# A change to a kernel

A Trainium2 kernel in Tile for eight cores. Each change is traced through the code before it is run; then its result is given, and at the end why.

## The reference

~~~python
import numpy as np
import jax
import jax.numpy as jnp
def _softmax(x, axis=-1):
    return jax.nn.softmax(x, axis=axis)
def _gelu(x):
    return jax.nn.gelu(x, approximate=True)
def _silu(x):
    return jax.nn.silu(x)
def _sigmoid(x):
    return jax.nn.sigmoid(x)
def _layernorm(x, axis=-1, eps=1e-05):
    m = jnp.mean(x, axis=axis, keepdims=True)
    v = jnp.var(x, axis=axis, keepdims=True)
    return (x - m) / jnp.sqrt(v + eps)
def _scatter_add(tgt, idx, src, axis=0):
    return tgt.at[idx].add(src)
def _segment_sum(src, seg, n):
    return jax.ops.segment_sum(src, seg, n)
kernel_name = 'mk_adaln_d1_jaxref_r8_d22552'
def setup_float32(seed: int=0):
    np.random.seed(seed)
    _w = jnp.asarray
    def _L0_attn_setup():
        import jax, jax.numpy as jnp
        import numpy as np
        H = 16
        KVH = 4
        D = 128
        HID = 256
        EPS = 1e-06
        GROUPS = H // KVH
        def elu_plus_one(x):
            return jax.nn.elu(x) + 1.0
        def _repeat_kv(x, b, s):
            x = x.reshape(b, s, KVH, 1, D)
            x = jnp.broadcast_to(x, (b, s, KVH, GROUPS, D))
            return x.reshape(b, s, H * D)
        def _split_heads(x, b, s, nh):
            return x.reshape(b, s, nh, D).transpose(0, 2, 1, 3)
        key = jax.random.key(0)
        ks = jax.random.split(key, 8)
        s = 0.02
        return {'hidden_states': jax.random.normal(ks[0], (2, 512, HID), jnp.float32), 'Wq': jax.random.normal(ks[1], (H * D, HID), jnp.float32) * s, 'bq': jnp.zeros((H * D,), jnp.float32), 'Wk': jax.random.normal(ks[2], (KVH * D, HID), jnp.float32) * s, 'bk': jnp.zeros((KVH * D,), jnp.float32), 'Wv': jax.random.normal(ks[3], (KVH * D, HID), jnp.float32) * s, 'bv': jnp.zeros((KVH * D,), jnp.float32), 'Wo': jax.random.normal(ks[4], (HID, H * D), jnp.float32) * s}
    _L0_attn_in = _L0_attn_setup()
    def _L0_ffn_setup():
        import jax, jax.numpy as jnp
        import numpy as np
        TOP_K = 4
        NUM_EXPERTS = 16
        key = jax.random.key(0)
        ks = jax.random.split(key, 6)
        B, S, H, I, E = (2, 128, 256, 224, NUM_EXPERTS)
        return {'x': jax.random.normal(ks[0], (B, S, H), dtype=jnp.float32), 'router_w': jax.random.normal(ks[1], (E, H), dtype=jnp.float32) * 0.02, 'expert_bias': jnp.zeros((E,), dtype=jnp.float32), 'gate_proj': jax.random.normal(ks[2], (E, H, I), dtype=jnp.float32) * 0.02, 'up_proj': jax.random.normal(ks[3], (E, H, I), dtype=jnp.float32) * 0.02, 'down_proj': jax.random.normal(ks[4], (E, I, H), dtype=jnp.float32) * 0.02}
    _L0_ffn_in = _L0_ffn_setup()
    _L0_c = _w((lambda *s: np.random.randn(*s).astype(np.float32) * 0.05)(8, 256))
    _L0_wmod = _w((lambda *s: np.random.randn(*s).astype(np.float32) * 0.05)(256, 6 * 256) * 256 ** (-0.5))
    _d = {'L0_attn_hidden_states': _L0_attn_in['hidden_states'], 'L0_attn_Wq': _L0_attn_in['Wq'], 'L0_attn_bq': _L0_attn_in['bq'], 'L0_attn_Wk': _L0_attn_in['Wk'], 'L0_attn_bk': _L0_attn_in['bk'], 'L0_attn_Wv': _L0_attn_in['Wv'], 'L0_attn_bv': _L0_attn_in['bv'], 'L0_attn_Wo': _L0_attn_in['Wo'], 'L0_ffn_router_w': _L0_ffn_in['router_w'], 'L0_ffn_expert_bias': _L0_ffn_in['expert_bias'], 'L0_ffn_gate_proj': _L0_ffn_in['gate_proj'], 'L0_ffn_up_proj': _L0_ffn_in['up_proj'], 'L0_ffn_down_proj': _L0_ffn_in['down_proj'], 'L0_c': _L0_c, 'L0_wmod': _L0_wmod}
    _x0 = _d['L0_attn_hidden_states']
    _d['L0_attn_hidden_states'] = jax.random.normal(jax.random.fold_in(jax.random.key(0), 1), (8, 256, 256), dtype=_x0.dtype)
    del _x0
    return _d
def reference_float32(L0_attn_hidden_states, L0_attn_Wq, L0_attn_bq, L0_attn_Wk, L0_attn_bk, L0_attn_Wv, L0_attn_bv, L0_attn_Wo, L0_ffn_router_w, L0_ffn_expert_bias, L0_ffn_gate_proj, L0_ffn_up_proj, L0_ffn_down_proj, L0_c, L0_wmod):
    def _L0_attn_ref(hidden_states, Wq, bq, Wk, bk, Wv, bv, Wo):
        import jax, jax.numpy as jnp
        import numpy as np
        H = 16
        KVH = 4
        D = 128
        HID = 256
        EPS = 1e-06
        GROUPS = H // KVH
        def elu_plus_one(x):
            return jax.nn.elu(x) + 1.0
        def _repeat_kv(x, b, s):
            x = x.reshape(b, s, KVH, 1, D)
            x = jnp.broadcast_to(x, (b, s, KVH, GROUPS, D))
            return x.reshape(b, s, H * D)
        def _split_heads(x, b, s, nh):
            return x.reshape(b, s, nh, D).transpose(0, 2, 1, 3)
        b, s, _ = hidden_states.shape
        q = hidden_states @ Wq.T + bq
        k = hidden_states @ Wk.T + bk
        v = hidden_states @ Wv.T + bv
        k = _repeat_kv(k, b, s)
        v = _repeat_kv(v, b, s)
        q = _split_heads(q, b, s, H)
        k = _split_heads(k, b, s, H)
        v = _split_heads(v, b, s, H)
        sq = elu_plus_one(q)
        sk = elu_plus_one(k)
        kv = jnp.einsum('bhsd,bhse->bhde', sk, v)
        qkv = jnp.einsum('bhsd,bhde->bhse', sq, kv)
        k_sum = sk.sum(axis=2)
        norm = jnp.einsum('bhsd,bhd->bhs', sq, k_sum)
        attn = qkv / (norm[..., None] + EPS)
        attn = attn.transpose(0, 2, 1, 3).reshape(b, s, H * D)
        return attn @ Wo.T
    def _L0_ffn_ref(x, router_w, expert_bias, gate_proj, up_proj, down_proj):
        import jax, jax.numpy as jnp
        import numpy as np
        TOP_K = 4
        NUM_EXPERTS = 16
        logits = jnp.einsum('bsh,eh->bse', x, router_w) + expert_bias
        scores = jax.nn.softmax(logits, axis=-1)
        top_w, top_idx = jax.lax.top_k(scores, TOP_K)
        top_w = top_w / jnp.sum(top_w, axis=-1, keepdims=True)
        g = jnp.einsum('bsh,khe->bske', x, gate_proj)
        u = jnp.einsum('bsh,khe->bske', x, up_proj)
        act = jax.nn.silu(g) * u
        out = jnp.einsum('bske,keh->bskh', act, down_proj)
        sel = jnp.take_along_axis(out, top_idx[..., None], axis=2)
        return jnp.sum(sel * top_w[..., None], axis=2)
    x = L0_attn_hidden_states
    mod = (_silu(L0_c) @ L0_wmod).reshape(L0_c.shape[0], 6, 1, -1)
    sa, ca, ga, sb, cb, gb = (mod[:, 0], mod[:, 1], mod[:, 2], mod[:, 3], mod[:, 4], mod[:, 5])
    ga = (2 * (ga >= 0) - 1) * jnp.maximum(jnp.abs(ga), 0.25)
    gb = (2 * (gb >= 0) - 1) * jnp.maximum(jnp.abs(gb), 0.25)
    h = _layernorm(x, axis=-1) * (1 + ca) + sa
    x = x + ga * _L0_attn_ref(h, L0_attn_Wq, L0_attn_bq, L0_attn_Wk, L0_attn_bk, L0_attn_Wv, L0_attn_bv, L0_attn_Wo)
    h = _layernorm(x, axis=-1) * (1 + cb) + sb
    x = x + gb * _L0_ffn_ref(h, L0_ffn_router_w, L0_ffn_expert_bias, L0_ffn_gate_proj, L0_ffn_up_proj, L0_ffn_down_proj)
    return x
_drawn_inputs = setup_float32
def setup_float32(seed=0):
    import zlib
    import numpy as np
    out = dict(_drawn_inputs(seed))
    spreads = {'L0_attn_bq': (0.0, 2.0),
     'L0_attn_bk': (0.0, 2.0),
     'L0_attn_bv': (0.0, 0.392),
     'L0_ffn_expert_bias': (0.0, 0.8)}
    factors = {'L0_attn_Wq': 86.956,
     'L0_attn_Wk': 22.541,
     'L0_attn_Wv': 8.0,
     'L0_ffn_router_w': 8.0,
     'L0_ffn_gate_proj': 8.0,
     'L0_ffn_up_proj': 8.0,
     'L0_ffn_down_proj': 8.0,
     'L0_c': 2.676,
     'L0_wmod': 2.673}
    for name, (base, spread) in spreads.items():
        noise = np.random.default_rng([zlib.crc32(name.encode()), seed]).standard_normal(out[name].shape)
        drawn = base * np.exp(spread * noise) if base else spread * noise
        out[name] = jnp.asarray(drawn.astype(out[name].dtype))
    for name, factor in factors.items():
        out[name] = (out[name] * factor).astype(out[name].dtype)
    return out
def setup_inputs():
    return {k: jnp.asarray(v).astype(jnp.bfloat16) for k, v in setup_float32(0).items()}
def reference(**inputs):
    out = reference_float32(**{k: v.astype(jnp.float32) for k, v in inputs.items()})
    return jax.tree.map(lambda v: v.astype(jnp.bfloat16), out)
~~~

## The kernel

This version passes the check below.

~~~python
import concourse.bass as bass
import concourse.tile as tile
from concourse import mybir
from concourse.masks import make_identity
from concourse.replica_groups import get_cc_xor_peer_info
BF = mybir.dt.bfloat16
F32 = mybir.dt.float32
ALU = mybir.AluOpType
ACT = mybir.ActivationFunctionType
SH = ("core_a", "core_b", "hbm")
H, KVH, D, HID, S = 16, 4, 128, 256, 256
E, I = 16, 224
def input_shard_spec():
    return {
        "L0_attn_hidden_states": (SH, None, None),
        "L0_c": (SH, None),
    }
def kernel(tc, ins, outs):
    nc = tc.nc
    with tc.sbuf_pool(name="const", bufs=1) as cp, \
            tc.sbuf_pool(name="work", bufs=3) as wp, \
            tc.psum_pool(name="ps", bufs=2) as pp, \
            tc.manual_schedule():
        body(tc, nc, ins, outs, cp, wp, pp)
def body(tc, nc, ins, outs, cp, wp, pp):
    x_d = ins["L0_attn_hidden_states"]
    out_d = outs[0]
    def ps(tag, shape=(128, 512), dt=F32):
        return pp.tile(list(shape), dt, tag=tag, name="ps_" + tag, bufs=2)
    rot = [0]
    def nxt(shape=(128, 512), dt=F32):
        rot[0] += 1
        return ps("abr"[(rot[0] - 1) % 3], shape, dt)
    x_sb = cp.tile([128, 2, HID], BF, name="x_sb")
    nc.sync.dma_start(out=x_sb[:], in_=x_d[0].rearrange("(t p) h -> p t h", p=128))
    c_sb = cp.tile([2, 128], BF, name="c_sb")
    nc.scalar.dma_start(out=c_sb[:], in_=ins["L0_c"].rearrange("o (k p) -> (o k) p", p=128))
    wm1 = cp.tile([128, 2, 768], BF, name="wm1")
    wmod_r = ins["L0_wmod"].rearrange("(k p) m -> p k m", p=128)
    nc.sync.dma_start(out=wm1[:, :, 0:512], in_=wmod_r[:, :, 0:512])
    fill = cp.tile([128, 512], BF, name="fill")
    nc.vector.memset(fill[:], 0.0)
    dmo = cp.tile([128, 1], F32, name="dmo")
    nc.scalar.activation(dmo[:], fill[:, 0:1], ACT.Exp)
    bkv = cp.tile([128, 1024], BF, name="bkv")
    nc.gpsimd.memset(bkv[:, 0:512], 0.0)
    for j, nm_ in enumerate(("L0_attn_bk", "L0_attn_bv")):
        nc.scalar.dma_start(out=bkv[0:1, 512 * j:512 * j + 512], in_=ins[nm_].rearrange("(o d) -> o d", o=1))
    bq_r = cp.tile([16, 128], BF, name="bq_r")
    nc.scalar.dma_start(out=bq_r[:], in_=ins["L0_attn_bq"].rearrange("(h p) -> h p", h=16))
    wk = cp.tile([128, 2, 512], BF, name="wk")
    wv = cp.tile([128, 2, 512], BF, name="wv")
    wq = cp.tile([128, 2, 2048], BF, name="wq")
    wo = cp.tile([128, H, HID], BF, name="wo")
    wm2 = cp.tile([128, 2, 768], BF, name="wm2")
    gw = cp.tile([128, 2, E, I], BF, name="gw")
    uw = cp.tile([128, 2, E, I], BF, name="uw")
    dw = cp.tile([128, 28, HID], BF, name="dw")
    rw_r = cp.tile([16, HID], BF, name="rw_r")
    ebb = cp.tile([128, 16], BF, name="ebb")
    nc.sync.dma_start_transpose(out=wk[:], in_=ins["L0_attn_Wk"][:, :])
    nc.sync.dma_start_transpose(out=wv[:], in_=ins["L0_attn_Wv"][:, :])
    def load_q(lo, hi):
        nc.sync.dma_start_transpose(out=wq[:, :, lo:hi], in_=ins["L0_attn_Wq"][lo:hi, :])
    def load_o(i):
        nc.sync.dma_start_transpose(out=wo[:, 8 * i:8 * i + 8, :],
                                    in_=ins["L0_attn_Wo"][:, 1024 * i:1024 * i + 1024])
    load_q(0, 512)
    load_q(512, 1024)
    load_q(1024, 1536)
    load_o(0)
    load_q(1536, 2048)
    load_o(1)
    nc.sync.dma_start(out=wm2[:], in_=wmod_r[:, :, 768:1536])
    dflat = ins["L0_ffn_down_proj"].rearrange("e i h -> (e i) h").rearrange("(q m c) h -> q m c h", q=4, c=7)
    dw_v = dw[:].rearrange("p (q c) h -> p q c h", q=4)
    def load_up(q, w_, nm_):
        es = slice(4 * q, 4 * q + 4)
        src = ins[nm_].rearrange("e (p k) i -> k p e i", k=2)
        for k in range(2):
            nc.sync.dma_start(out=w_[:, k, es, :], in_=src[k, :, es, :])
    def load_gu(q):
        load_up(q, gw, "L0_ffn_gate_proj")
        load_up(q, uw, "L0_ffn_up_proj")
    def load_d(q):
        nc.sync.dma_start(out=dw_v[:, q], in_=dflat[q])
    for q in range(4):
        load_gu(q)
        load_d(q)
    def chunks(w_, q, k):
        v_ = w_[:, k, 4 * q:4 * q + 4, :].rearrange("p e i -> p (e i)")
        return v_.rearrange("p (m c) -> p c m", c=7)
    ident = cp.tile([128, 128], BF, name="ident")
    make_identity(nc, ident[:])
    epst = cp.tile([128, 1], F32, name="epst")
    nc.gpsimd.memset(epst[:], 1e-5)
    mhalf = cp.tile([128, 2], F32, name="mhalf")
    nc.gpsimd.memset(mhalf[:], -0.5)
    ones = cp.tile([128, 256], BF, name="ones")
    nc.gpsimd.memset(ones[:], 1.0)
    every = [cp.tile([128, 8, HID], BF, name=f"every{t}") for t in range(2)]
    nc.vector.memset(every[0][:, 4:8], 0.0)
    nc.gpsimd.memset(every[0][:, 0:4], 0.0)
    def ln_rstd(mv, n, eng=None):
        rs = wp.tile([128, n], F32, name=f"rs{n}")
        ve = wp.tile([128, n], F32, name=f"ve{n}")
        (eng or nc.gpsimd).tensor_scalar(ve[:], mv, 1e-5, None, op0=ALU.add)
        nc.gpsimd.tensor_tensor(rs[:], ve[:], mhalf[:, 0:n], ALU.pow)
        return rs
    def ln_xn(src, mean, rstd):
        xn = wp.tile([128, HID], BF, name="xn")
        nc.vector.tensor_scalar(xn[:], src, mean, rstd, op0=ALU.subtract, op1=ALU.mult)
        return xn
    def ln_T(xn, strided, tps):
        for k in range(2):
            v_ = xn[:].rearrange("p (m k) -> p k m", k=2)[:, k] if strided else xn[:, 128 * k:128 * k + 128]
            nc.tensor.transpose(tps[k][:], v_, ident[:])
    def ln_evac(tps, hT, t, mod):
        tok = slice(128 * t, 128 * t + 128)
        nc.vector.tensor_scalar(hT[0][:, tok], tps[0][:], mod[:, 2:3], mod[:, 0:1], op0=ALU.mult, op1=ALU.add)
        nc.scalar.activation(hT[1][:, tok], tps[1][:], ACT.Identity, bias=mod[:, 1:2], scale=mod[:, 3:4])
    def warm(n, w=512):
        w_ = ps("acc")
        for _ in range(n):
            nc.tensor.matmul(w_[:, 0:w], fill[:, 0:128], fill[:, 0:w], start=True, stop=True)
    warm(9, 256)
    cT = ps("r", (128, 2), BF)
    nc.tensor.transpose(cT[:], c_sb[:], ident[0:2, 0:2])
    warm(4, 256)
    def row_mm(j):
        p = ps("b")
        n = 1 if j else 128
        nc.tensor.matmul(p[:], ones[0:n, 0:128], bkv[0:n, 512 * j:512 * j + 512], start=True, stop=True)
        return p
    bkp = row_mm(0)
    st = wp.tile([128, 2, 6], F32, name="st")
    mvs, rss = [], []
    cm = wp.tile([128, 2], F32, name="cm")
    def ln1_aggr(t):
        mv = wp.tile([128, 2], F32, name="mv")
        nc.vector.bn_aggr(mv[:], st[:, t])
        mvs.append(mv)
        rss.append(ln_rstd(mv[:, 1:2], 1, nc.vector if t else None))
    nc.vector.bn_stats(st[:, 0], x_sb[:, 0, :])
    nc.vector.tensor_scalar(cm[:], cT[:], -80.0, None, op0=ALU.max)
    ln1_aggr(0)
    ec = wp.tile([128, 2], F32, name="ec")
    nc.scalar.activation(ec[:], cm[:], ACT.Exp, scale=-1.0)
    nc.vector.bn_stats(st[:, 1], x_sb[:, 1, :])
    ec1 = wp.tile([128, 2], F32, name="ec1")
    nc.vector.tensor_scalar(ec1[:], ec[:], 1.0, None, op0=ALU.add)
    scu = cp.tile([128, 2], F32, name="scu")
    nc.vector.tensor_copy(scu[:], cT[:])
    rc = cp.tile([128, 2], F32, name="rc")
    nc.vector.reciprocal(rc[:], ec1[:])
    ln1_aggr(1)
    scT = cp.tile([128, 2, 1], BF, name="scT")
    nc.vector.tensor_tensor(scT[:, :, 0], scu[:], rc[:], ALU.mult)
    nc.gpsimd.dma_start(out=wm1[:, :, 512:768], in_=wmod_r[:, :, 512:768])
    nc.gpsimd.memset(every[1][:], 0.0)
    nc.gpsimd.dma_start(out=rw_r[:], in_=ins["L0_ffn_router_w"][:, :])
    nc.gpsimd.dma_start(out=ebb[:], in_=ins["L0_ffn_expert_bias"][:].partition_broadcast(128))
    scL = cp.tile([128, 2, 1], BF, name="scL")
    def gate_cols(x_, n):
        s_ = wp.tile([128, n], F32, name=f"gs{n}")
        nc.gpsimd.tensor_scalar(s_[:], x_[:], 0.0, 2.0, op0=ALU.is_ge, op1=ALU.mult)
        nc.gpsimd.tensor_scalar(s_[:], s_[:], -1.0, None, op0=ALU.add)
        m_ = wp.tile([128, n], F32, name=f"gm{n}")
        nc.gpsimd.tensor_tensor(m_[:], x_[:], s_[:], ALU.mult)
        nc.gpsimd.tensor_scalar(m_[:], m_[:], 0.25, None, op0=ALU.max)
        g_ = wp.tile([128, n], F32, name=f"gc{n}")
        nc.gpsimd.tensor_tensor(g_[:], m_[:], s_[:], ALU.mult)
        return g_
    def split_cols(g_, n):
        gh = wp.tile([128, n, 1], BF, name=f"gh{n}")
        nc.gpsimd.tensor_copy(gh[:, :, 0], g_[:])
        gl = wp.tile([128, n, 1], BF, name=f"gl{n}")
        nc.gpsimd.tensor_tensor(gl[:, :, 0], g_[:], gh[:, :, 0], ALU.subtract)
        return gh, gl
    def gate_rows(gh, gl, n, tag, name):
        return gate_ev(gate_mm(gh, gl, n, ps(tag, (128, n, 128))), n, name)
    def gate_mm(gh, gl, n, gp):
        for j in range(n):
            nc.tensor.matmul(gp[:, j, :], gh[:, j].broadcast_to([128, 128]), ident[:], start=True, stop=False)
            nc.tensor.matmul(gp[:, j, :], gl[:, j].broadcast_to([128, 128]), ident[:], start=False, stop=True)
        return gp
    def gate_ev(gp, n, name):
        gg = cp.tile([128, n * 128], F32, name=name)
        nc.scalar.copy(gg[:], gp[:].rearrange("p j h -> p (j h)"))
        return gg
    def mod_mm(p, w, views, parts):
        for j, v_ in enumerate(views):
            todo = [(k, q) for k in range(2) for q in parts]
            for n, (k, q) in enumerate(todo):
                nc.tensor.matmul(p[:, j:j + 1], v_(w[:, k]), q[:, k], start=(n == 0), stop=(n == len(todo) - 1))
    def mod_evac(p, name):
        m = cp.tile([128, 4], F32, name=name)
        nc.vector.tensor_copy(m[:, 0:2], p[:, 0:2])
        nc.vector.tensor_scalar(m[:, 2:4], p[:, 2:4], 1.0, None, op0=ALU.add)
        return m
    pA = ps("r", (128, 4))
    mod_mm(pA, wm1, [lambda w, c0=c0: w[:, c0:c0 + 128] for c0 in (0, 128, 256, 384)], (scT,))
    warm(1, 128)
    hT = [cp.tile([128, S], BF, name=f"hT{k}") for k in range(2)]
    kps, vps = [], []
    def proj(t, tag, w_, lst):
        p = ps(tag)
        for k in range(2):
            nc.tensor.matmul(p[:], hT[k][:, 128 * t:128 * t + 128], w_[:, k, :], start=(k == 0), stop=(k == 1))
        lst.append(p)
    def k_mm(t):
        proj(t, "acc", wk, kps)
    def v_mm(t):
        proj(t, "b", wv, vps)
    def xn1(t):
        return ln_xn(x_sb[:, t, :], mvs[t][:, 0:1], rss[t][:])
    def xT(t, xn):
        tp = [ps(tag, (128, 128), BF) for tag in "ar"]
        ln_T(xn, False, tp)
        ln_evac(tp, hT, t, modA)
    bk1 = cp.tile([128, 512], F32, name="bk1")
    bvr = cp.tile([128, 512], BF, name="bvr")
    nc.scalar.activation(bk1[:], bkp[:], ACT.Copy, bias=1.0)
    xn = xn1(0)
    modA = mod_evac(pA, "modA")
    tps1 = [[ps(tag, (128, 128), BF) for tag in "ar"] for _ in range(2)]
    ln_T(xn, False, tps1[0])
    bvp = row_mm(1)
    xn = xn1(1)
    ln_evac(tps1[0], hT, 0, modA)
    ln_T(xn, False, tps1[1])
    ln_evac(tps1[1], hT, 1, modA)
    scf = wp.tile([128, 2], F32, name="scf")
    nc.vector.tensor_tensor(scf[:], scu[:], rc[:], ALU.mult)
    nc.vector.tensor_tensor(scL[:, :, 0], scf[:], scT[:, :, 0], ALU.subtract)
    k_mm(0)
    k_mm(1)
    nc.scalar.copy(bvr[:], bvp[:])
    v_mm(0)
    v_mm(1)
    pG = ps("r", (128, 2))
    mod_mm(pG, wm1, [lambda w, c0=c0: w[:, c0:c0 + 128] for c0 in (512, 640)], (scT, scL))
    sk = cp.tile([128, 2, 512], BF, name="sk")
    v = cp.tile([128, 2, 512], BF, name="v")
    xks, eks = [], []
    def k_x(t):
        xk = wp.tile([128, 512], BF, name="xk")
        nc.vector.tensor_tensor(xk[:], kps[t][:], bk1[:], ALU.add)
        yk = wp.tile([128, 512], BF, name="yk")
        nc.vector.tensor_scalar(yk[:], xk[:], -1.0, 0.0, op0=ALU.add, op1=ALU.min)
        ek = wp.tile([128, 512], BF, name="ek")
        nc.scalar.activation(ek[:], yk[:], ACT.Exp)
        xks.append(xk)
        eks.append(ek)
    def k_elu(t):
        nc.vector.tensor_tensor(sk[:, t, :], xks[t][:], eks[t][:], ALU.max)
    def v_ev(t):
        nc.vector.tensor_tensor(v[:, t, :], vps[t][:], bvr[:], ALU.add)
    k_x(0)
    k_x(1)
    gax = wp.tile([128, 2], F32, name="gax")
    nc.vector.tensor_copy(gax[:], pG[:])
    gah, gal = split_cols(gate_cols(gax, 2), 2)
    v_ev(0)
    k_elu(0)
    k_elu(1)
    sq = cp.tile([128, H, S], BF, name="sq")
    aT = cp.tile([128, H, S], BF, name="aT")
    mw = cp.tile([128, H, HID], BF, name="mw")
    wog = cp.tile([128, H, HID], BF, name="wog")
    xqs, yqs, eqs, nms, nes, rns, rbs, mps = {}, {}, {}, {}, {}, {}, {}, {}
    def q_mm(p):
        qp = ps("a", (128, 2, S))
        for i in range(2):
            cols = slice(128 * (2 * p + i), 128 * (2 * p + i) + 128)
            for k in range(2):
                nc.tensor.matmul(qp[:, i, :], wq[:, k, cols], hT[k][:], start=(k == 0), stop=(k == 1))
        return qp
    def q_xq(p, qp):
        xq = wp.tile([128, 2, S], BF, name="xq", bufs=6)
        for i in range(2):
            nc.scalar.activation(xq[:, i], qp[:, i], ACT.Identity, bias=bq1[:, 2 * p + i:2 * p + i + 1])
        xqs[p] = xq
    def q_yq(p):
        yq = wp.tile([128, 2, S], BF, name="yq", bufs=4)
        nc.vector.tensor_scalar(yq[:], xqs[p][:], -1.0, 0.0, op0=ALU.add, op1=ALU.min)
        yqs[p] = yq
    def q_exp(p):
        eq = wp.tile([128, 2, S], BF, name="eq", bufs=4)
        nc.scalar.activation(eq[:], yqs[p][:], ACT.Exp)
        eqs[p] = eq
    def q_max(p):
        nc.vector.tensor_tensor(sq[:, 2 * p:2 * p + 2, :], xqs[p][:], eqs[p][:], ALU.max)
    def a_nm(p):
        g = p // 2
        nm = ps("r", (128, 4))
        for i in range(2):
            for t in range(2):
                nc.tensor.matmul(nm[:, 2 * i + t:2 * i + t + 1], sq[:, 2 * p + i, 128 * t:128 * t + 128],
                                 ksum[:, g:g + 1], start=True, stop=True)
        nms[p] = nm
    def a_ne(p):
        ne = wp.tile([128, 4], F32, name="ne")
        nc.vector.tensor_scalar(ne[:], nms[p][:], 1e-6, None, op0=ALU.add)
        nes[p] = ne
    def a_rn(p):
        ne = nes[p]
        rn = wp.tile([128, 4, 1], BF, name="rn")
        with nc.allow_low_precision("bf16 operand of the broadcast matmul"):
            nc.vector.reciprocal(rn[:, :, 0], ne[:])
        rns[p] = rn
    def a_m(p):
        mp = ps("b")
        nc.tensor.matmul(mp[:], kvT[:, p // 2, :], wog[:, 2 * p:2 * p + 2, :].rearrange("p i h -> p (i h)"),
                         start=True, stop=True)
        mps[p] = mp
    def a_mev(p):
        copy = nc.scalar.copy
        copy(mw[:, 2 * p:2 * p + 2, :].rearrange("p i h -> p (i h)"), mps[p][:])
    def wo_gate(p):
        nc.gpsimd.tensor_tensor(wog[:, 2 * p:2 * p + 2, :], wo[:, 2 * p:2 * p + 2, :],
                                gga[:].unsqueeze(1).broadcast_to([128, 2, HID]), ALU.mult)
    def a_rb(p):
        rb = ps("r" if p < 5 else "a", (128, 4, 128))
        for j in range(4):
            nc.tensor.matmul(rb[:, j, :], rns[p][:, j].broadcast_to([128, 128]), ident[:], start=True, stop=True)
        rbs[p] = rb
    def a_mul(p, t=None):
        tok = slice(0, S) if t is None else slice(128 * t, 128 * t + 128)
        nc.vector.tensor_tensor(aT[:, 2 * p:2 * p + 2, tok], sq[:, 2 * p:2 * p + 2, tok],
                                rbs[p][:].rearrange("p (i t) s -> p i (t s)", i=2)[:, :, tok], ALU.mult)
    def a_res(t):
        nc.tensor.matmul(acc[t][:], ident[:], x_sb[:, t, :], start=True, stop=False)
    acc = []
    def a_wo(p, t):
        for i in range(2):
            h = 2 * p + i
            nc.tensor.matmul(acc[t][:], aT[:, h, 128 * t:128 * t + 128], mw[:, h, :], start=False, stop=(h == H - 1))
    kvT = cp.tile([128, KVH, 128], BF, name="kvT")
    ksum = cp.tile([128, KVH], BF, name="ksum")
    bqT = ps("r", (128, 16), BF)
    nc.tensor.transpose(bqT[:], bq_r[:], ident[0:16, 0:16])
    bq1 = cp.tile([128, 16], F32, name="bq1")
    nc.scalar.activation(bq1[:], bqT[:], ACT.Copy, bias=1.0)
    q_xq(0, q_mm(0))
    qp1 = q_mm(1)
    q_yq(0)
    q_xq(1, qp1)
    q_exp(0)
    v_ev(1)
    qp2 = q_mm(2)
    ksp = ps("r", (128, KVH))
    for g in range(KVH):
        for t in range(2):
            nc.tensor.matmul(ksp[:, g:g + 1], sk[:, t, 128 * g:128 * g + 128], ones[:, 0:1],
                             start=(t == 0), stop=(t == 1))
    q_yq(1)
    nc.vector.tensor_copy(ksum[:], ksp[:])
    q_max(0)
    q_xq(2, qp2)
    q_exp(1)
    q_yq(2)
    gga = gate_rows(gah, gal, 2, "r", "gga")
    for p in range(8):
        wo_gate(p)
    qps = {3: q_mm(3)}
    a_nm(0)
    kvp = ps("b", (128, KVH, 128))
    for g in range(KVH):
        gs_ = slice(128 * g, 128 * g + 128)
        for t in range(2):
            nc.tensor.matmul(kvp[:, g, :], v[:, t, gs_], sk[:, t, gs_], start=(t == 0), stop=(t == 1))
    acc += [ps("acc", (128, HID)) for _ in range(2)]
    def mod_late():
        pB = ps("a", (128, 6))
        v2 = lambda c0, k: (lambda w: w[:, c0:c0 + 256].rearrange("p (m k) -> p k m", k=2)[:, k])
        mod_mm(pB[:, 0:4], wm2, [v2(0, 0), v2(0, 1), v2(256, 0), v2(256, 1)], (scT,))
        v1 = lambda c0: (lambda w: w[:, c0:c0 + 128])
        mod_mm(pB[:, 4:6], wm2, [v1(512), v1(640)], (scT, scL))
        gbx = wp.tile([128, 2], F32, name="gbx")
        nc.scalar.copy(gbx[:], pB[:, 4:6])
        modB = cp.tile([128, 4], F32, name="modB")
        nc.scalar.copy(modB[:, 0:2], pB[:, 0:2])
        nc.scalar.activation(modB[:, 2:4], pB[:, 2:4], ACT.Copy, bias=1.0)
        return modB, gbx
    def rw_mm():
        rp = ps("b", (128, 2, 16), BF)
        for k in range(2):
            nc.tensor.transpose(rp[:, k, :], rw_r[:].rearrange("e (m k) -> e k m", k=2)[:, k], ident[0:16, 0:16])
        return rp
    def gate_b():
        nonlocal gbh, gbl
        gbh, gbl = split_cols(gate_cols(gbx, 2), 2)
    gbh = gbl = None
    order = {
        0: ("nm1", "rb0"),
        1: ("nm2", "m0", "rb1"),
        2: ("nm3", "m1", "rb2"),
        3: ("nm4", "rb3"),
        4: ("res", "wo0", "nm5", "m2", "wo1", "rb4"),
        5: ("m3", "nm6", "mod", "m4", "rb5"),
        6: ("m5", "nm7", "rb6", "m6"),
        7: ("wo2", "rb7", "m7", "wo3", "wo4", "wo5"),
    }
    late = []
    for s in range(8):
        if s + 3 < 8:
            q_xq(s + 3, qps[s + 3])
        if s + 2 < 8:
            q_exp(s + 2)
        while late:
            a_mev(late.pop(0))
        if s + 1 < 8:
            q_max(s + 1)
        a_ne(s)
        if s >= 6:
            a_rn(s)
        if s > 0:
            a_mul(s - 1)
        if s < 6:
            a_rn(s)
        if s == 0:
            nc.vector.tensor_copy(kvT[:], kvp[:])
        if s + 3 < 8:
            q_yq(s + 3)
        if s + 4 < 8:
            qps[s + 4] = q_mm(s + 4)
        for step in order[s]:
            if step == "res":
                a_res(0)
                a_res(1)
            elif step == "mod":
                modB, gbx = mod_late()
                gate_b()
            elif step[:2] == "wo":
                a_wo(int(step[2]), 0)
            elif step[:2] == "nm":
                a_nm(int(step[2]))
            elif step[:2] == "rb":
                a_rb(int(step[2]))
            else:
                a_m(int(step[1]))
                if s < 4:
                    late.append(int(step[1]))
                else:
                    a_mev(int(step[1]))
        if s == 7:
            nc.scalar.activation(dmo[:], epst[:], ACT.Sqrt)
    for t in range(2):
        a_mul(7, t)
    a_wo(6, 0)
    a_wo(7, 0)
    rwp = rw_mm()
    for p in range(7):
        a_wo(p, 1)
    x1 = cp.tile([128, 2, HID], F32, name="x1")
    dwg = cp.tile([128, 28, HID], BF, name="dwg")
    h2T = [cp.tile([128, S], BF, name=f"h2T{k}") for k in range(2)]
    wrt = [cp.tile([128, 16, 32], BF, name=f"wrt{t}") for t in range(2)]
    wb = [cp.tile([128, 4, 1, 128], BF, name=f"wb{t}") for t in range(2)]
    def ln2_bn(t):
        st2 = wp.tile([128, 6], F32, name="st2")
        nc.vector.bn_stats(st2[:], acc[t][:])
        return st2
    def ln2_aggr(st2):
        mv2 = wp.tile([128, 2], F32, name="mv2")
        nc.vector.bn_aggr(mv2[:], st2[:])
        return mv2
    def ln2_xn(t, mv2, rs):
        return ln_xn(acc[t][:], mv2[:, 0:1], rs[:])
    def keep_x1(t):
        nc.scalar.copy(x1[:, t, :], acc[t][:])
    def gate_dw(q):
        for c in range(7 * q, 7 * q + 7, 2):
            n = min(2, 7 * q + 7 - c)
            nc.gpsimd.tensor_tensor(dwg[:, c:c + n, :], dw[:, c:c + n, :],
                                    ggb[:].unsqueeze(1).broadcast_to([128, n, HID]), ALU.mult)
    def r_logits(t, lp):
        for k in range(2):
            nc.tensor.matmul(lp[:], h2T[k][:, 128 * t:128 * t + 128], rw[:, k, :], start=(k == 0), stop=False)
        nc.tensor.matmul(lp[:], ident[:], ebb[:], start=False, stop=True)
        return lp
    def r_max(lp):
        mx = wp.tile([128, 8], F32, name="mx")
        nc.vector.max(mx[:], lp[:])
        nm_ = wp.tile([128, 1], F32, name="nmx")
        nc.vector.tensor_scalar(nm_[:], mx[:, 0:1], -0.5, None, op0=ALU.mult)
        top = wp.tile([128, 16], F32, name="top")
        nc.vector.tensor_scalar(top[:], lp[:], mx[:, 3:4], None, op0=ALU.is_ge)
        th = wp.tile([128, 16], F32, name="th")
        nc.scalar.activation(th[:], lp[:], ACT.Tanh, bias=nm_[:], scale=0.5)
        return top, th
    def r_w(t, top, th):
        dn = wp.tile([128, 16], F32, name="dn")
        nc.vector.tensor_scalar(dn[:], th[:], -1.0, 1.0, op0=ALU.mult, op1=ALU.add)
        up_ = wp.tile([128, 16], F32, name="up_")
        nc.vector.scalar_tensor_tensor(up_[:], th[:], 1.0, top[:], op0=ALU.add, op1=ALU.mult)
        rd = wp.tile([128, 16], F32, name="rd")
        nc.vector.reciprocal(rd[:], dn[:])
        yield
        em = wp.tile([128, 16, 1], F32, name="em")
        sm = wp.tile([128, 1], F32, name="sm")
        nc.vector.scalar_tensor_tensor(em[:, :, 0], up_[:], 1.0, rd[:], op0=ALU.mult, op1=ALU.mult, accum_out=sm[:])
        yield
        rsm = wp.tile([128, 1], F32, name="rsm")
        nc.vector.reciprocal(rsm[:], sm[:])
        yield
        nc.scalar.activation(wrt[t][:], em[:].broadcast_to([128, 16, 32]), ACT.Copy, scale=rsm[:])
        yield
    def r_wb(t):
        wbp = nxt((128, 4, 128))
        for q in range(4):
            nc.tensor.matmul(wbp[:, q, :], wrt[t][:, 4 * q:4 * q + 4, :].rearrange("p e r -> p (e r)"), ident[:],
                             start=True, stop=True)
        nc.scalar.copy(wb[t][:, :, 0, :], wbp[:])
    act = cp.tile([128, 2, 28, 128], BF, name="act")
    units = [(q, t, c0, min(c0 + 4, 7)) for a in range(2) for t in range(2) for q in (2 * a, 2 * a + 1) for c0 in (0, 4)]
    units = units[:10] + [units[12], units[10], units[11], units[13]] + units[14:]
    gus, pas = {}, {}
    def up(n, mid=None):
        q, t, c0, c1 = units[n]
        g_ = nxt((128, 4, 128))
        lp = mid and nxt((128, 16))
        u_ = nxt((128, 4, 128))
        for w_, p_ in ((gw, g_), (uw, u_)):
            order = [(c, k) for c in range(c0, c1) for k in range(2)]
            if mid and w_ is gw:
                order.sort(key=lambda ck: ck[1])
            for i, (c, k) in enumerate(order):
                one = mid and w_ is gw
                nc.tensor.matmul(p_[:, c - c0, :], chunks(w_, q, k)[:, c, :], h2T[k][:, 128 * t:128 * t + 128],
                                 start=(i == 0 if one else k == 0), stop=(i == len(order) - 1 if one else k == 1))
            if mid and w_ is gw:
                mid(lp)
        sg = wp.tile([128, 4, 128], BF, name="sg")
        nc.scalar.activation(sg[:, 0:c1 - c0, :], g_[:, 0:c1 - c0, :], ACT.Silu)
        gus[n] = (sg, u_)
        if mid:
            return lp
    def pmul(n):
        q, t, c0, c1 = units[n]
        sg, u_ = gus[n]
        pa = wp.tile([128, 4, 128], BF, name="pa", bufs=5)
        nc.vector.tensor_tensor(pa[:, 0:c1 - c0, :], sg[:, 0:c1 - c0, :], u_[:, 0:c1 - c0, :], ALU.mult)
        pas[n] = pa
    def amul(n):
        q, t, c0, c1 = units[n]
        m = c1 - c0
        nc.vector.tensor_tensor(act[:, t, 7 * q + c0:7 * q + c1, :], pas[n][:, 0:m, :],
                                wb[t][:, q].broadcast_to([128, m, 128]), ALU.mult)
    oacc = [None, None]
    last0 = []
    def down(n):
        q, t, c0, c1 = units[n]
        if oacc[t] is None:
            oacc[t] = ps("acc", (128, HID))
        if n == 11:
            last0.append(nxt((128, HID)))
        for c in range(7 * q + c0, 7 * q + c1):
            if t == 0 and q == 3:
                nc.tensor.matmul(last0[0][:], act[:, t, c, :], dw[:, c, :], start=(c == 21), stop=(c == 27))
            else:
                nc.tensor.matmul(oacc[t][:], act[:, t, c, :], dwg[:, c, :], start=(c == 0),
                                 stop=(c == (27 if t else 20)))
    mine = [cp.tile([128, HID], BF, name=f"mine{t}") for t in range(2)]
    with tc.collective(replica_groups=[list(range(8))], shared_outs=[e_[:] for e_ in every], sems=2) as cc:
        lg = wp.tile([128, HID], F32, name="lg")
        def gate0():
            nc.vector.tensor_tensor(lg[:], last0[0][:], ggb[:], ALU.mult)
        def finish(t):
            if t == 0:
                nc.vector.tensor_tensor(mine[t][:], lg[:], x1[:, t, :], ALU.add)
            else:
                nc.vector.tensor_tensor(mine[t][:], oacc[t][:], x1[:, t, :], ALU.add)
            E = mybir.EngineType
            for arm in tc.SwitchCoreId([E.Pool, E.SP] + [E.Activation] * t, n=128):
                first = arm.logical - arm.logical % 8
                to0 = [get_cc_xor_peer_info(first + r, r) for r in range(8)]
                r = arm.logical % 8
                if r == 0:
                    nc.sync.dma_start(out=out_d[0, 128 * t:128 * t + 128, :], in_=mine[t][:])
                    if t == 0:
                        cc.wait_entry_barrier(synchronizes=[])
                    cc.wait_inc(cc.sems[t], sum(bin(i.peer_dma_mask).count("1") for i in to0[1:]), acquire=[every[t][:]])
                    for a, b in ((1, 5), (5, 8)):
                        (nc.scalar if a > 1 and t else nc.sync).dma_start(
                            out=out_d[a:b, 128 * t:128 * t + 128, :].rearrange("r p h -> p r h"), in_=every[t][:, a:b, :])
                else:
                    cc.remote_dma(every[t][:, r, :], mine[t][:], remote_sem=cc.sems[t], pid=to0[r].peer_pid,
                                  routing_id=to0[r].peer_routing_id, dma_engine_mask=to0[r].peer_dma_mask)
        mv0 = ln2_aggr(ln2_bn(0))
        sd0 = wp.tile([128, 1], F32, name="sd0")
        nc.scalar.activation(sd0[:], mv0[:, 1:2], ACT.Sqrt, bias=epst[:])
        nc.scalar.activation(dmo[:], fill[:, 0:1], ACT.Silu)
        rs0 = wp.tile([128, 1], F32, name="rs0")
        nc.vector.reciprocal(rs0[:], sd0[:])
        xn0 = ln2_xn(0, mv0, rs0)
        tp0 = [nxt((128, 128), BF) for _ in range(2)]
        ln_T(xn0, True, tp0)
        a_wo(7, 1)
        rw = cp.tile([128, 2, 16], BF, name="rw")
        nc.vector.tensor_copy(rw[:], rwp[:])
        ggp = gate_mm(gbh, gbl, 2, nxt((128, 2, 128)))
        ln_evac(tp0, h2T, 0, modB)
        st2_1 = ln2_bn(1)
        ggb = gate_ev(ggp, 2, "ggb")
        mv1 = ln2_aggr(st2_1)
        rs1_ = ln_rstd(mv1[:, 1:2], 1, nc.vector)
        for q in range(4):
            gate_dw(q)
        lp0 = up(0, lambda lp: r_logits(0, lp))
        top0, th0 = r_max(lp0)
        keep_x1(0)
        xn1_ = ln2_xn(1, mv1, rs1_)
        pmul(0)
        rw0 = r_w(0, top0, th0)
        next(rw0)
        up(1)
        tp1 = [nxt((128, 128), BF) for _ in range(2)]
        ln_T(xn1_, True, tp1)
        ln_evac(tp1, h2T, 1, modB)
        next(rw0)
        pmul(1)
        next(rw0)
        up(2)
        next(rw0)
        up(3)
        pmul(2)
        lp1 = r_logits(1, nxt((128, 16)))
        top1, th1 = r_max(lp1)
        up(4)
        r_wb(0)
        keep_x1(1)
        pmul(3)
        rw1 = r_w(1, top1, th1)
        next(rw1)
        up(5)
        next(rw1)
        pmul(4)
        next(rw1)
        amul(0)
        amul(1)
        next(rw1)
        up(6)
        amul(2)
        down(0)
        down(1)
        amul(3)
        pmul(5)
        r_wb(1)
        down(2)
        up(7)
        down(3)
        amul(4)
        amul(5)
        pmul(6)
        amul(6)
        down(4)
        down(5)
        for n in range(8, 16):
            up(n)
            pmul(n - 1)
            if n == 15:
                gate0()
            amul(n - 1)
            if n == 12:
                nc.vector.tensor_tensor(x1[:, 0, :], oacc[0][:], x1[:, 0, :], ALU.add)
            if n < 12 and n != 9:
                down(n - 2)
            if n == 13:
                down(11)
            if n == 14:
                down(12)
        pmul(15)
        finish(0)
        amul(15)
        for n in (7, 10, 13, 14, 15):
            down(n)
        finish(1)
~~~

## The check

Each version is built for the chip and then run in the instruction-level simulator with its race detector on. The run must end, and the outputs must be finite and agree with the reference within bounds. A version can fail by a data race, a semaphore race, a deadlock, NaN or inf, wrong values, a read of memory that it has not written, or a refusal by the build. The simulator fills memory that was never written with NaN and refuses most reads of bytes that still belong to an earlier tile. Tile gives a tile its slot at its first write; tiles of one tag take their slots in the order in which the code first writes them, while other ready work may be reordered; a deadlock over slots is found when the kernel is built.

## Change 1, to the kernel above

~~~diff
--- before.py
+++ after.py
@@ -276,21 +276,20 @@
             for k in range(2):
                 nc.tensor.matmul(qp[:, i, :], wq[:, k, cols], hT[k][:], start=(k == 0), stop=(k == 1))
         return qp
-    def q_xq(p, qp):
-        xq = wp.tile([128, 2, S], BF, name="xq", bufs=6)
-        for i in range(2):
-            nc.scalar.activation(xq[:, i], qp[:, i], ACT.Identity, bias=bq1[:, 2 * p + i:2 * p + i + 1])
-        xqs[p] = xq
-    def q_yq(p):
-        yq = wp.tile([128, 2, S], BF, name="yq", bufs=4)
-        nc.vector.tensor_scalar(yq[:], xqs[p][:], -1.0, 0.0, op0=ALU.add, op1=ALU.min)
-        yqs[p] = yq
     def q_exp(p):
         eq = wp.tile([128, 2, S], BF, name="eq", bufs=4)
-        nc.scalar.activation(eq[:], yqs[p][:], ACT.Exp)
+        for i in range(2):
+            nc.scalar.activation(eq[:, i], qps[p][:, i], ACT.Exp, bias=bq0[:, 2 * p + i:2 * p + i + 1])
         eqs[p] = eq
+    def q_min(p):
+        yq = wp.tile([128, 2, S], BF, name="yq", bufs=4)
+        nc.vector.tensor_scalar(yq[:], eqs[p][:], 1.0, None, op0=ALU.min)
+        yqs[p] = yq
     def q_max(p):
-        nc.vector.tensor_tensor(sq[:, 2 * p:2 * p + 2, :], xqs[p][:], eqs[p][:], ALU.max)
+        for i in range(2):
+            h = 2 * p + i
+            nc.vector.scalar_tensor_tensor(sq[:, h, :], qps[p][:, i], bq1[:, h:h + 1], yqs[p][:, i],
+                                           op0=ALU.add, op1=ALU.max)
     def a_nm(p):
         g = p // 2
         nm = ps("r", (128, 4))
@@ -321,7 +320,7 @@
         nc.gpsimd.tensor_tensor(wog[:, 2 * p:2 * p + 2, :], wo[:, 2 * p:2 * p + 2, :],
                                 gga[:].unsqueeze(1).broadcast_to([128, 2, HID]), ALU.mult)
     def a_rb(p):
-        rb = ps("r" if p < 5 else "a", (128, 4, 128))
+        rb = ps("r" if p < 6 else "a", (128, 4, 128))
         for j in range(4):
             nc.tensor.matmul(rb[:, j, :], rns[p][:, j].broadcast_to([128, 128]), ident[:], start=True, stop=True)
         rbs[p] = rb
@@ -341,29 +340,29 @@
     bqT = ps("r", (128, 16), BF)
     nc.tensor.transpose(bqT[:], bq_r[:], ident[0:16, 0:16])
     bq1 = cp.tile([128, 16], F32, name="bq1")
-    nc.scalar.activation(bq1[:], bqT[:], ACT.Copy, bias=1.0)
-    q_xq(0, q_mm(0))
-    qp1 = q_mm(1)
-    q_yq(0)
-    q_xq(1, qp1)
+    bq0 = cp.tile([128, 16], F32, name="bq0")
+    nc.scalar.copy(bq0[:], bqT[:])
+    nc.vector.tensor_scalar(bq1[:], bqT[:], 1.0, None, op0=ALU.add)
+    qps = {}
+    qps[0] = q_mm(0)
+    qps[1] = q_mm(1)
     q_exp(0)
-    v_ev(1)
-    qp2 = q_mm(2)
     ksp = ps("r", (128, KVH))
     for g in range(KVH):
         for t in range(2):
             nc.tensor.matmul(ksp[:, g:g + 1], sk[:, t, 128 * g:128 * g + 128], ones[:, 0:1],
                              start=(t == 0), stop=(t == 1))
-    q_yq(1)
+    v_ev(1)
+    q_exp(1)
+    q_min(0)
     nc.vector.tensor_copy(ksum[:], ksp[:])
     q_max(0)
-    q_xq(2, qp2)
-    q_exp(1)
-    q_yq(2)
+    q_min(1)
+    qps[2] = q_mm(2)
+    q_exp(2)
     gga = gate_rows(gah, gal, 2, "r", "gga")
     for p in range(8):
         wo_gate(p)
-    qps = {3: q_mm(3)}
     a_nm(0)
     kvp = ps("b", (128, KVH, 128))
     for g in range(KVH):
@@ -393,21 +392,17 @@
         gbh, gbl = split_cols(gate_cols(gbx, 2), 2)
     gbh = gbl = None
     order = {
-        0: ("nm1", "rb0"),
-        1: ("nm2", "m0", "rb1"),
-        2: ("nm3", "m1", "rb2"),
-        3: ("nm4", "rb3"),
-        4: ("res", "wo0", "nm5", "m2", "wo1", "rb4"),
+        0: ("nm1", "q", "rb0"),
+        1: ("nm2", "q", "m0", "rb1"),
+        2: ("nm3", "q", "m1", "rb2"),
+        3: ("nm4", "q", "rb3"),
+        4: ("res", "wo0", "nm5", "q", "m2", "wo1", "rb4"),
         5: ("m3", "nm6", "mod", "m4", "rb5"),
         6: ("m5", "nm7", "rb6", "m6"),
         7: ("wo2", "rb7", "m7", "wo3", "wo4", "wo5"),
     }
     late = []
     for s in range(8):
-        if s + 3 < 8:
-            q_xq(s + 3, qps[s + 3])
-        if s + 2 < 8:
-            q_exp(s + 2)
         while late:
             a_mev(late.pop(0))
         if s + 1 < 8:
@@ -421,12 +416,13 @@
             a_rn(s)
         if s == 0:
             nc.vector.tensor_copy(kvT[:], kvp[:])
-        if s + 3 < 8:
-            q_yq(s + 3)
-        if s + 4 < 8:
-            qps[s + 4] = q_mm(s + 4)
+        if s + 2 < 8:
+            q_min(s + 2)
         for step in order[s]:
-            if step == "res":
+            if step == "q":
+                qps[s + 3] = q_mm(s + 3)
+                q_exp(s + 3)
+            elif step == "res":
                 a_res(0)
                 a_res(1)
             elif step == "mod":
~~~

### Trace

1. The diff, hunk by hunk.
 - Hunk 1: `q_xq` and `q_yq` go. `q_exp` now reads `qps[p]` (PSUM tag "a", one 2 KiB bank) with bias `bq0`. `q_min` caps `eq` at 1 into `yq`. `q_max` reads PSUM again through `scalar_tensor_tensor` with `bq1` and writes `sq`.
 - Hunk 2: `rb5` moves from tag "a" to "r".
 - Hunk 3: new tile `bq0`; `bq1` moves from ScalarE to VectorE; the prologue order of q 0..2, `ksp` and `v_ev(1)` changes.
 - Hunks 4 and 5: `q_mm(s+3)` and `q_exp(s+3)` become step "q" in `order` for s = 0..4; `q_min(s+2)` replaces `q_yq`.

2. Names and first writes. `bq0` is written by `nc.scalar.copy(bq0[:], bqT[:])` before `q_exp(0)`. `bq1` is written in full by the VectorE add before `q_max(0)`. `qps = {}` is set in `body` before the closure `q_exp` is called, and `qps[0]`, `qps[1]` are filled before `q_exp(0)`. `xqs` is left unused. `q_exp` covers i = 0,1 over 256 columns each, so all of `eq` is written. Nothing is read unwritten.

3. Are the operands legal? `q_exp`: PSUM fp32 input, a [128,1] fp32 bias, bf16 SBUF output. `q_max`: in0 in PSUM, `yq` in SBUF, scalar `bq1` in SBUF, output in SBUF. The Trainium skill's PSUM page allows one PSUM tensor input for a VectorE instruction; here there is exactly one. `qp[:, i]` is 256 fp32, shape [128,256], as are `yqs[p][:, i]` and `sq[:, h, :]`. Legal.

4. Can ScalarE and VectorE meet in one bank? For `qps[p]`, `q_max(p)` needs `yqs[p]`, written by `q_min(p)`, which needs both halves of `eqs[p]`. Data dependencies order the two engines, and the matmuls precede both. For `bqT`, the ScalarE copy and the VectorE add are two reads with no data dependency; a collision there would be real. Tile tracks bank overlap and serialises a same-bank pair of two engines within one tensor, reads included, so these are ordered too.

5. Do the "a" slots close into a cycle? Two slots. q0 and q1 take them after the `tps1` tiles, which `ln_evac` has released. q2 needs q0 released, by `q_max(0)`, which stands before `qps[2] = q_mm(2)` and needs `q_min(0)`, `q_exp(0)`. At s=0, `q_max(1)` precedes step "q" = q3. At s=2, `q_max(3)` precedes q5. At s=4, `q_max(5)` precedes q7. At s=5 `pB` takes q6's slot, released by `q_max(6)` at the head of that trip. At s=6 `rb6` takes q7's, released by `q_max(7)`. At s=7 `rb7` takes `pB`'s, released by the copies into `gbx` and `modB`. Every release stands earlier in the code than the write that needs it.

6. The "r" slots with `rb5` added: ..., nm5, rb4, nm6, rb5, nm7. At s=5, nm6 takes nm5's slot after `a_ne(5)`, and rb5 takes rb4's after `a_mul(4)`. At s=6, nm7 takes nm6's after `a_ne(6)`; rb5 is released by `a_mul(5)`. In the prologue `bqT`, `ksp`, gate tile, nm0: the gate tile needs both `bqT` reads done, and they stand first; nm0 needs `ksum`'s copy, which also precedes. No cycle.

7. The "b" slots: `kvp` follows vps0 and vps1. `v_ev(0)` precedes the prologue and `v_ev(1)` is still before `kvp`. m0 takes vps1's slot. m1 takes `kvp`'s after the `kvT` copy at s=0. m2 at s=4 takes m0's after `a_mev(0)` at s=2. Closed.

8. SBUF rings: `eq` has 4 buffers and is freed by `q_min`; at s=0 live ones are q2 and q3. `yq` has 4 and is freed by `q_max`. The six `xq` buffers disappear, so space shrinks while `bq0` adds 64 bytes per partition. Nothing waits forever. In the engine order at s=0, PE issues nm1, q3, rb0; nm1 needs `q_max(1)`, rb0 needs `a_rn(0)`, both already issued on VectorE.

9. Is the algebra equal to elu+1? New: max(x+1, min(exp(x),1)), with x = q + bias. For x > 0 it is x+1; for x ≤ 0, exp(x) ≥ x+1 and exp(x) ≤ 1, so exp(x). The final value is right, provided the intermediate is well behaved.

10. What range does `ACT.Exp` now see? Before, it saw `yq` = min(x,0), never positive. Now it sees x itself, with no clamp. `Wq` is normal × 0.02 × 86.956, standard deviation 1.74. The layernormed row has norm about sqrt(256) = 16. The modulation is small: silu(c) is about 0.07, `wmod` about 0.0084, summed over 256 gives about 0.01. So q has standard deviation about 27.8, and the bias adds spread 2. fp32 exp overflows above about 88.7, near 3.2 deviations, one tail about 7e-4. One core holds 256 × 2048 = 524288 values of q, so some hundreds overflow on each core. The bf16 `eq` tops out at nearly the same place.

11. Is an overflow harmless? ScalarE gives +Inf for +Inf per the Trainium skill's activation page; for a finite input past the range it does not state the high saturation result in numbers, but exp's true value there lies outside fp32 and bf16. `eq` therefore receives inf. `q_min` would turn it into 1 and `q_max` would select x+1, so the output itself would stay finite. The check, however, names NaN or inf as a failure, met also on the way, and `eq` is an instruction's output tile in SBUF. The inf stands there before any cap: `nc.scalar.activation(eq[:, i], qps[p][:, i], ACT.Exp, ...)` writes it, and `q_min` only reads it afterwards. The K path keeps its cap before the exponential (`yk`), and `cm` is limited to -80 before its exponential, so only the Q path is exposed.

12. Weighing. Slots, ordering, operands and algebra close. What remains is the uncapped exponential over a q with deviation near 28, which yields inf at the first `q_exp` calls on every schedule. The uncertainty is only whether an inf that is later capped away is counted; the forecast is that it is, at the first ScalarE write into `eq`.

Verdict before the run: it produces NaN or inf (chance of passing: 20 in 100).

### Result

The version produced NaN or inf.

~~~text
concourse.bass_interp.WorkerFailure: Worker process crashed during simulation: 1 (exit code 1), 2 (exit code 1), 3 (exit code 1), 4 (exit code 1), 5 (exit code 1), 6 (exit code 1), 7 (exit code 1), 8 (exit code 1)
Worker 1 raised bass_rust.NonfiniteError: dt.float32@ps_a_331_set:[[512, 128], [1, 256]]_acted has 149 nonfinite elements, 0.4547119140625%
(The other workers' errors are in this exception's `raised`, and on stderr.)
~~~

## Trying a fix

Steps 10 to 12 of the trace found this fault. Worker 1 names the fp32 activation result over one `ps_a` half, 128 by 256: 149 of 32768 are nonfinite, the printed 0.4547%. The cap must precede `ACT.Exp`, without relying on q's range; the count exceeds the estimated tail.

~~~diff
--- before.py
+++ after.py
@@ -279,6 +279,8 @@
     def q_exp(p):
         eq = wp.tile([128, 2, S], BF, name="eq", bufs=4)
+        nq = wp.tile([128, 2, S], BF, name="nq", bufs=2)
         for i in range(2):
-            nc.scalar.activation(eq[:, i], qps[p][:, i], ACT.Exp, bias=bq0[:, 2 * p + i:2 * p + i + 1])
+            nc.scalar.activation(nq[:, i], qps[p][:, i], ACT.Relu, bias=bq0[:, 2 * p + i:2 * p + i + 1], scale=-1.0)
+        nc.scalar.activation(eq[:], nq[:], ACT.Exp, scale=-1.0)
         eqs[p] = eq
     def q_min(p):
@@ -342,5 +344,5 @@
     bq1 = cp.tile([128, 16], F32, name="bq1")
     bq0 = cp.tile([128, 16], F32, name="bq0")
-    nc.scalar.copy(bq0[:], bqT[:])
+    nc.scalar.activation(bq0[:], bqT[:], ACT.Copy, scale=-1.0)
     nc.vector.tensor_scalar(bq1[:], bqT[:], 1.0, None, op0=ALU.add)
     qps = {}
~~~

With `bq0` negated, `nq` is max(-x, 0), so `ACT.Exp` with scale -1 sees min(x, 0) and cannot overflow. `q_min` then stays as a harmless cap, and `q_max` still reads PSUM. `nq` adds two buffers of 1 KiB where six `xq` buffers left; its reader follows its writers on ScalarE, so no slot cycle arises. Its bf16 rounding matches the old `yq`. The remaining risk is a second fault in the reordered prologue, hidden until now. Chance of passing: 87 in 100.

The patched version passed the check.

The run confirms that bounding the argument cures the overflow; the patched version was not run on a chip. The fused `q_max` and the dropped `xq` stay. Given up is `ACT.Exp` reading PSUM directly: ScalarE gains a Relu pass through `nq`. `q_min` is now redundant. One reading is false, "Its bf16 rounding matches the old `yq`": the old path rounded x + 1 into bf16 `xq` first, while `nq` is rounded once.

## Why change 1 failed

The checker raises on a nonfinite activation result, before any later minimum; that rule comes from the message. In the passing kernel `q_yq` took the minimum with 0.0 before `q_exp`, so the exponential never saw a positive argument.

On a chip the cap would discard the overflow, so only the checker objects (not run).

The trace in hindsight. Steps 10 and 11 decided it, and their counts hold: the deviation of 27.8, the 88.7 limit and the 524288 values.

The tail near 7e-4 predicts about 23 overflows in 32768 elements, against the 149 reported, so the Gaussian estimate is low for this tile. A correlation between the drawn inputs and `Wq` is possible but not shown.

Step 12 left open whether a later-capped inf counts; the message settles that it does. The trip that failed cannot be read from `ps_a_331`, so "the first `q_exp` calls" remains likely only. The slot arguments of steps 5 to 7 agree with both runs, and the patched version, which keeps those slots, also passed.

To carry over. When a change moves a clamp from the argument of an exponential to its result, bound the argument from the input scales, because this checker rejects a nonfinite activation result even where the next instruction would cap it.
